# A change to a kernel

A Trainium2 kernel in raw Bass. Each change is traced through the code before it is run; then its result is given, and at the end why.

## The inputs

The reference program's inputs, by name, type and shape:

~~~text
L0_attn_x: float32 [8, 512, 256]
L0_attn_Wq: float32 [256, 256]
L0_attn_bq: float32 [256]
L0_attn_Wk: float32 [256, 256]
L0_attn_bk: float32 [256]
L0_attn_Wv: float32 [256, 256]
L0_attn_bv: float32 [256]
L0_attn_Wo: float32 [256, 256]
L0_attn_bo: float32 [256]
L0_ffn_w_gate: int32 [768, 256]
L0_ffn_w_up: int32 [768, 256]
L0_ffn_w_down: int32 [256, 768]
L1_attn_Wq: float32 [1024, 256]
L1_attn_Wk: float32 [1024, 256]
L1_attn_Wv: float32 [1024, 256]
L1_attn_Wo: float32 [256, 1024]
L1_ffn_W_r: float32 [256, 256]
L1_ffn_W_k: float32 [256, 256]
L1_ffn_W_v: float32 [256, 256]
L1_ffn_mu_r: float32 [256]
L1_ffn_mu_k: float32 [256]
~~~

## The kernel

This version passes the check below. Parts that the changes do not touch are left out, as marked.

~~~python
import numpy as np
import concourse.bass as bass
from concourse import mybir
from contextlib import ExitStack
F32 = mybir.dt.float32
F32R = mybir.dt.float32r
I32 = mybir.dt.int32
BF16 = mybir.dt.bfloat16
ALU = mybir.AluOpType
ACT = mybir.ActivationFunctionType
BATCH, T, D = 8, 512, 256
P = 128
NT = T // P
# ... lines 14 to 24 left out
NP1 = H1 // 2
# ... lines 26 to 31 left out
    def __init__(self, sem, per, before=0):
        self.sem, self.per, self.before = sem, per, before
    def at(self, i, n):
        return i * self.per + n + self.before
class Ring:
    def __init__(self, banks, full, free, before=0):
        self.banks, self.full, self.free = banks, full, free
        full.before, free.before = before, before + len(banks)
    def bank(self, n):
        return self.banks[n % len(self.banks)]
# ... lines 42 to 57 left out
def hold(nc, holder, ones):
    nc.gpsimd.tensor_tensor(holder, ones[:, 0:1], ones[:, 1:2], ALU.mult)
# ... lines 60 to 77 left out
class Weights:
# ... lines 79 to 90 left out
    def high(self, act, n):
        act.wait_ge(self.loaded[n % self.slots], 16 * (n // self.slots + 1))
        self.nc.scalar.activation(self.plan[n][1], self.raw(n), ACT.Copy).then_inc(self.high_done, 1)
# ... lines 94 to 97 left out
class Norm:
# ... lines 99 to 124 left out
    def apply(self, out, src, t):
        return self.nc.vector.tensor_scalar(out, src, self.mv[:, t, 0:1], self.rstd[:, t:t + 1],
                                            ALU.subtract, ALU.mult)
# ... lines 128 to 138 left out
def phase1(nc, block, ctx, memory, a, x_mid, tok, banks, ident, expo):
    def sb(name, shape, dt=F32):
        return memory.enter_context(nc.sbuf_tensor("l0_" + name, shape, dt))
    def sbr(name, shape, dt=F32):
        return memory.enter_context(nc.sbuf_tensor("l0_" + name, shape, dt, side="right"))
# ... lines 144 to 148 left out
    wo = [sbr("wo" + s, [P, NC, D], F32R) for s in ("_hi", "_lo")]
    wgu = [sbr("wgu" + s, [P, NC, 2 * HID], F32R) for s in ("_hi", "_lo")]
    wd = [sbr("wd" + s, [P, NM, D], F32R) for s in ("_hi", "_lo")]
    b_qkv = sb("b_qkv", [P, 3 * D])
    b_o = sbr("b_o", [P, D])
# ... lines 154 to 168 left out
    att = sbr("att", [P, NT, D])
    yT = [sbr("yT" + s, [P, NC, T], F32R) for s in ("_hi", "_lo")]
    xn = sbr("xn", [P, NT, D])
    x1 = sbr("x1", [P, NT, D])
    gated = sbr("gated", [P, 2, T])
    hid = sbr("hid", [P, 2, T])
# ... lines 175 to 178 left out
    norm_f = Norm(nc, sbr, sig, expo, "f", 3)
    with nc.sbuf_tensor("l0_staging", [P, 2 * NM, T], F32, side="right") as raw:
        pass
    hT = [sbr("hT" + s, [P, NM, T], F32R) for s in ("_hi", "_lo")]
# ... lines 183 to 204 left out
    for step in range(4):
        for j in range(4):
            scores = [("score", 2 * (step - 1) + j - 2, u) for u in range(UNITS)] if j >= 2 and step >= 1 else []
            heads += [("max", 4 * step + j)]
            heads += scores[0:3]
            heads += [("maxT", step - 1)] if j == 0 and step >= 1 else []
            heads += fill[4 * step + j]
            heads += [("pv", step - 2)] if j == 1 and step >= 2 else []
            heads += [("outT", step - 2)] if j == 3 and step >= 2 else []
            heads += scores[3:5]
    last = [[("score", p, u) for u in range(UNITS)] for p in (6, 7)]
    heads += [("maxT", 3), ("x_stats",), ("down", 0), ("pv", 2), ("x_norm",)]
    heads += last[0][0:3] + [("down", 1), ("outT", 2)] + last[0][3:5] + last[1][0:3] + [("down", 2)] + last[1][3:5]
    heads += [("down", 3), ("x2_stats",), ("pv", 3), ("outT", 3)]
# ... lines 219 to 221 left out
    order = front + heads + [("x_T", t) for t in range(NT)] + [("x2_norm",), ("loaded",)]
    ffn = {"att_T", "o", "o_stats", "o_norm", "x1_stats", "x1_norm", "x1_T", "gate", "up", "gated", "hidden", "hidden_parts", "down", "x2_stats", "x2_norm"}
    first = {"x_stats", "x_norm", "x_T"}
    loading = {"load", "loaded"}
    attention = {name for name, *_ in order} - ffn - first - loading
    def run(pieces, stages):
        for name, *k in order:
# ... lines 229 to 240 left out
    for name, *k in order:
        if name in ("x_T", "pv", "outT"):
# ... lines 243 to 256 left out
    ring_d = Ring(banks[0:3], sig("d_full", len(du)), sig("d_free", len(du)), before=NT)
# ... lines 258 to 301 left out
    def _(sp):
# ... lines 303 to 312 left out
        def next_x(i):
            sp.wait_ge(ring_d.full.sem, ring_d.arrived(i - 1, du["x_T", NT - 1]))
# ... lines 315 to 337 left out
    def _(pool):
# ... lines 339 to 355 left out
        def bias(i, t):
# ... lines 357 to 361 left out
            for e in range(2):
                s = sin[:, t, 8 * e:8 * e + 8].unsqueeze(1).broadcast_to([P, 2 * H0, 8])
                nc.gpsimd.tensor_tensor(r[:, :, e, :], x[:, :, 1 - e, :], s, ALU.mult).then_inc(rot_ready.sem, 1)
# ... lines 365 to 390 left out
    def _(act):
# ... lines 392 to 398 left out
        nc.scalar.activation(identr[:], ident[:], ACT.Copy).then_inc(identr_ready, 1)
        for b in range(len(ring_s.banks)):
            nc.scalar.activation(act_holder[:, b:b + 1], expo[:, 0:1], ACT.Copy).then_inc(ring_s.free.sem, 1)
        def x_T(i, t):
            n = du["x_T", t]
            act.wait_ge(ring_d.full.sem, ring_d.arrived(i - 1, n))
            nc.scalar.activation(xT[0][:, :, t * P:(t + 1) * P],
                                 ring_d.bank(n)[:, 0:NC * P].rearrange("p (c q) -> p c q", c=NC),
                                 ACT.Copy).then_inc(xT_hi.sem, 1)
        def qk(i, t):
            n = su["qk", t]
            act.wait_ge(ring_s.full.sem, ring_s.arrived(i, n))
            nc.scalar.activation(qkb[:, t, :], ring_s.bank(n), ACT.Copy).then_inc(ring_s.free.sem, 1)
        def v(i, b):
            n = su["v", b]
            act.wait_ge(ring_s.full.sem, ring_s.arrived(i, n))
            nc.scalar.activation(v0[:, 2 * b:2 * b + 2, :, 0:HD0].rearrange("p t h r -> p (t h) r"),
                                 ring_s.bank(n).rearrange("p (h r) -> p h r", r=HD0), ACT.Copy).then_inc(ring_s.free.sem, 1)
        def parts(i, t):
# ... lines 418 to 420 left out
            for k, (stack, step) in enumerate(((stackq, 2), (stackk, 1))):
                st = stack[:, t % 2, :].rearrange("p (h s r) -> p h s r", s=ROW0 // HD0, r=HD0)
                full = rop[:, t, k * D:(k + 1) * D].rearrange("p (h r) -> p h r", r=HD0)
                nc.scalar.activation(st[:, :, 0:step + 1:step, :],
                                     full.unsqueeze(2).broadcast_to([P, H0, 2, HD0]),
                                     ACT.Copy).then_inc(stack_hi.sem, 1)
        def stack(i, t):
            for k, dst in (("q", qT), ("k", kT)):
                for half in range(2):
                    n = su["stack", t, k, half]
                    act.wait_ge(ring_s.full.sem, ring_s.arrived(i, n))
                    nc.scalar.activation(dst[:, 4 * half:4 * half + 4, t * P:(t + 1) * P],
                                         ring_s.bank(n).rearrange("p (a b) -> p a b", b=P),
                                         ACT.Copy).then_inc(ring_s.free.sem, 1)
        def row_max(i, g):
            n = su["maxT", g]
            act.wait_ge(ring_s.full.sem, ring_s.arrived(i, n))
            nc.scalar.activation(maxT[:, g % 2, :], ring_s.bank(n)[0:4, :], ACT.Copy,
                                 scale=-1.0).then_inc(ring_s.free.sem, 1)
        def score(i, p, u):
            if u == 0 and p >= PSLOTS:
                act.wait_ge(ring_d.full.sem, ring_d.arrived(i, du["pv", (p - PSLOTS) // 2]))
# ... lines 443 to 446 left out
        def y_T(name):
            def high(i, c):
                n = eu[name, c]
                act.wait_ge(ring_e.full.sem, ring_e.arrived(i, n))
                nc.scalar.activation(yT[0][:, c, :], ring_e.bank(n), ACT.Copy).then_inc(yT_hi.sem, 1)
            return high
        def hidden_high(i, m):
            act.wait_ge(ring_e.free.sem, ring_e.free.at(i, eu["up", m] + 1))
            nc.scalar.activation(hT[0][:, m, :], hid[:, m % 2, :], ACT.Copy).then_inc(hid_hi.sem, 1)
# ... lines 456 to 462 left out
        program(act, {"load": lambda i, n: weights.high(act, n), "x_T": x_T, "qk": qk, "v": v, "parts": parts, "stack": stack, "maxT": row_max, "score": score,
                      "att_T": y_T("att_T"), "x1_T": y_T("x1_T"), "gate": gate, "hidden_parts": hidden_high})
    @block.vector
    def _(dve):
# ... lines 467 to 481 left out
        def x_T(i, t):
            n = du["x_T", t]
# ... lines 484 to 487 left out
        def bias(i, t):
# ... lines 489 to 492 left out
            nc.vector.tensor_tensor(rop[:, t, :].rearrange("p (h r) -> p h r", r=HD0),
                                    qkb[:, t, :].rearrange("p (h r) -> p h r", r=HD0),
                                    c16, ALU.mult).then_inc(rope_cos.sem, 1)
# ... lines 496 to 512 left out
        def pv(i, g):
            n = du["pv", g]
            dve.wait_ge(ring_d.full.sem, ring_d.arrived(i, n))
            nc.vector.tensor_copy(outT[:], ring_d.bank(n)).then_inc(ring_d.free.sem, 1)
        def out_T(i, g):
# ... lines 518 to 520 left out
            nc.vector.reciprocal(rden[:].unsqueeze(3), view[:, :, :, HD0:HD0 + 1]).then_inc(rden_ready.sem, 1)
            dve.wait_ge(rden_ready.sem, rden_ready.at(i, g + 1))
            dst = att[:, :, 64 * g:64 * g + 64].rearrange("p t (j r) -> p t j r", r=HD0)
            nc.vector.tensor_tensor(dst, view[:, :, :, 0:HD0], rden[:].unsqueeze(3).broadcast_to([P, NT, 4, HD0]),
                                    ALU.mult).then_inc(ring_d.free.sem, 1)
# ... lines 526 to 556 left out
        def gate(i, m):
            dve.wait_ge(th_ready.sem, th_ready.at(i, m + 1))
            nc.vector.scalar_tensor_tensor(out=gated[:, m % 2, :], in0=gated[:, m % 2, :], scalar=1.0,
                                           in1=ring_e.bank(eu["gate", m]), op0=ALU.add,
                                           op1=ALU.mult).then_inc(ring_e.free.sem, 1)
        def hidden(i, m):
# ... lines 563 to 567 left out
            nc.vector.tensor_tensor(hid[:, m % 2, :], ring_e.bank(n), gated[:, m % 2, :], ALU.mult).then_inc(ring_e.free.sem, 1)
# ... lines 569 to 577 left out
        program(dve, {
            "load": lambda i, n: weights.low(dve, n), "x_stats": x_stats, "x_norm": x_norm, "x_T": x_T, "bias": bias, "v_bias": v_bias, "rope": rope, "max": row_max, "pv": pv,
# ... lines 580 to 583 left out
    def _(pe):
# ... lines 585 to 587 left out
        def x_T(i, t):
            n = du["x_T", t]
# ... lines 590 to 594 left out
        def qk(i, t):
            n = su["qk", t]
            pe.wait_ge(ring_d.free.sem, ring_d.free.at(i - 1, du["x_T", t] + 1))
# ... lines 598 to 651 left out
        def pv(i, g):
            n = du["pv", g]
            pe.wait_ge(ring_d.free.sem, ring_d.claim(i, n))
            pe.wait_ge(masked.sem, masked.at(i, 3 * (2 * g + 2)))
            for kt in range(NT):
                for j in range(4):
                    h = 4 * g + j
                    u, c0, c1 = unit_cols(j // 2, kt)
                    last = nc.tensor.matmul(ring_d.bank(n)[32 * j:32 * j + 32, kt * P:T], v0[:, kt, h, :],
                                            probs[:, (2 * g + j % 2) % PSLOTS, u, c0:c1], start=(kt == 0),
                                            stop=(kt == NT - 1), tile_position=(0, 32 * j))
            last.then_inc(ring_d.full.sem, 1)
        def out_T(i, g):
            n = du["outT", g]
            pe.wait_ge(ring_d.free.sem, ring_d.claim(i, n))
            pe.wait_ge(ring_d.free.sem, ring_d.free.at(i, du["pv", g] + 1))
            for t in range(NT):
                last = nc.tensor.transpose(ring_d.bank(n)[:, t * P:(t + 1) * P], outT[:, t * P:(t + 1) * P], ident[:])
            last.then_inc(ring_d.full.sem, 1)
        def y_T(name, src):
            def transposes(i, c):
                n = eu[name, c]
                pe.wait_ge(ring_e.free.sem, ring_e.claim(i, n))
                if name == "att_T":
                    pe.wait_ge(ring_d.free.sem, ring_d.free.at(i, du["outT", 3] + 1))
                else:
                    pe.wait_ge(yn_ready.sem, yn_ready.at(i, NT))
                for t in range(NT):
                    last = nc.tensor.transpose(ring_e.bank(n)[:, t * P:(t + 1) * P], src[:, t, c * P:(c + 1) * P], ident[:])
                last.then_inc(ring_e.full.sem, 1)
            return transposes
        def o(i, b):
            n = eu["o", b]
            pe.wait_ge(ring_e.free.sem, ring_e.claim(i, n))
            pe.wait_ge(ring_e.free.sem, ring_e.free.at(i, eu["att_T", NC - 1] + 1))
            for t in (2 * b, 2 * b + 1):
                last = token_major(nc, ring_e.bank(n)[:, (t % 2) * D:(t % 2 + 1) * D], yT, wo, t, slice(0, D), NC)
            last.then_inc(ring_e.full.sem, 1)
        def hidden_half(name, k):
            def products(i, m):
                n = eu[name, m]
                if name == "gate" and m == 0:
                    pe.wait_ge(ring_e.free.sem, ring_e.free.at(i, eu["x1_T", NC - 1] + 1))
                else:
                    pe.wait_ge(ring_e.free.sem, ring_e.claim(i, n))
                cols = slice(k * HID + m * P, k * HID + (m + 1) * P)
                width_major(nc, ring_e.bank(n), yT, wgu, cols, NC).then_inc(ring_e.full.sem, 1)
            return products
        def down(i, t):
            n = eu["down", t // 2]
            if t == 0:
                pe.wait_ge(hid_split.sem, hid_split.at(i, NM))
            if t % 2 == 0:
                pe.wait_ge(ring_e.free.sem, ring_e.claim(i, n))
            last = token_major(nc, ring_e.bank(n)[:, (t % 2) * D:(t % 2 + 1) * D], hT, wd, t, slice(0, D), NM)
            if t % 2:
                last.then_inc(ring_e.full.sem, 1)
        program(pe, {"loaded": lambda i: pe.wait_ge(weights.low_done, len(plan)), "x_T": x_T, "qk": qk, "v": v, "stack": stack, "max": row_max, "maxT": max_T, "score": score, "pv": pv,
                     "outT": out_T, "att_T": y_T("att_T", att), "x1_T": y_T("x1_T", xn), "o": o, "gate": hidden_half("gate", 0),
                     "up": hidden_half("up", 1), "down": down})
    return [piece for piece in order if piece[0] in ffn], tail_pieces
def phase2(nc, block, ctx, memory, a, x_mid, tok, banks, ident, expo, tail):
    def sb(name, shape, dt=F32):
        return memory.enter_context(nc.sbuf_tensor("l1_" + name, shape, dt))
    def sbr(name, shape, dt=F32):
        return memory.enter_context(nc.sbuf_tensor("l1_" + name, shape, dt, side="right"))
    def sem(name):
        return ctx.enter_context(nc.semaphore("l1_" + name))
    def sig(name, per):
        return Signal(sem(name), per)
    wq = [sb("wq" + s, [P, NC, F1], F32R) for s in ("_hi", "_lo")]
    wk = [sb("wk" + s, [P, NC, F1], F32R) for s in ("_hi", "_lo")]
    wv = [sb("wv" + s, [P, NC, F1], F32R) for s in ("_hi", "_lo")]
    wo = [sb("wo" + s, [P, NP1, D], F32R) for s in ("_hi", "_lo")]
    wrkv = [sb("wrkv" + s, [P, NC, 3 * D], F32R) for s in ("_hi", "_lo")]
    mu = sb("mu", [P, 2, NC])
    xin = sb("xin", [P, NT, D])
    xT = [sb("xT" + s, [P, NC, T], F32R) for s in ("_hi", "_lo")]
    qs = sbr("qs", [P, 2, 2, T], F32R)
    ks = sbr("ks", [P, 2, 2, T], F32R)
    kl = sbr("kl", [P, 2, 2, T], F32R)
    v1 = sbr("v1", [P, NT, H1, HD1])
# ... lines 734 to 740 stand in the diff
    xs = sbr("xs", [P, NC, T + 1])
    dx = sbr("dx", [P, NC, T])
    mix = sbr("mix", [P, 2, T])
    mixk = [sbr("mixk" + s, [P, NC, T], F32R) for s in ("_hi", "_lo")]
    with ExitStack() as shared:
        mixr = [shared.enter_context(nc.sbuf_tensor("l1_mixr" + s, [P, NC, T], F32R, side="right")) for s in ("_hi", "_lo")]
    kact = [sbr("kact" + s, [P, NC, T], F32R) for s in ("_hi", "_lo")]
    sig_r = sbr("sig_r", [P, NT, D])
    relu = dx
    pool_holder = sb("pool_holder", [P, NP1])
    dve_holder = sb("dve_holder", [P, len(banks)])
    act_holder = sb("act_holder", [P, len(banks)])
    norm_x = Norm(nc, sb, sig, expo, "x", 1)
    norm_f = Norm(nc, sb, sig, expo, "f", 3)
    flat = probs[:].rearrange("p a b c -> p (a b c)")
    staging = [flat[:, s * F1:(s + 1) * F1] for s in range(2 * UNITS * BANK // F1)]
    values = [("v", t, b) for t in range(NT) for b in range(2)]
    order = [("den_last",)] + values[0:1] + [("pv_last",)] + values[1:2] + [("q", 0)] + values[2:3] + [("k", 0)] + values[3:4]
    order += [("att_last",)] + values[4:6] + [("o_last",)] + [("o_stats",)]
    early = {3: [("x3_T", 0)], 6: [("r", 1)]}
    fill = {1: values[7:8] + [("o_norm",), ("x3_stats",)], 2: [("x3_norm",)], 3: [("x3_T", 1), ("mix", 0)], 4: [("mix", 1)],
            5: [("r", 0), ("x_stats",)], 6: [("key", 0), ("x_norm",)], 7: [("key", 1)]}
    for step in range(1, NP1 + 1):
        scores = [("score", step - 1, u) for u in range(UNITS)]
        projected = [("q", step), ("k", step)] if step < NP1 else []
# ... lines 766 to 779 stand in the diff
    attention = {name for name, *_ in order} - mixing - first
    def run(pieces, stages):
        for name, *k in order:
            for names, i in stages:
                if name in names and name in pieces:
                    pieces[name](i, *k)
    tail_order, tail_pieces = tail
    high = lambda *numbers: [("high", n) for n in numbers]
    low = lambda *numbers: [("low", n) for n in numbers]
    between = {("att_T", NC - 1): [("credit",)] + high(0, 1, 2, 3, 4), ("x1_T", 0): low(0), ("x1_T", NC - 1): low(1) + high(5, 6),
               ("hidden_parts", 0): low(2), ("hidden_parts", 1): low(3) + high(7), ("hidden_parts", 2): low(4) + high(8),
               ("hidden_parts", 3): low(5) + high(9), ("hidden_parts", 4): [("x_stats",)] + high(10),
               ("hidden_parts", 5): [("constants",), ("x_norm",)], ("down", 0): low(6, 7) + [("x_T", t) for t in range(NT)],
               ("down", 1): low(8, 9, 10) + high(11, 12, 13) + low(11, 12, 13) + high(14, 15) + low(14, 15)}
    def program(eng, pieces):
        for name, *k in tail_order:
            if name in tail_pieces[eng.engine]:
                tail_pieces[eng.engine][name](BATCH - 1, *k)
            for added, *k in between.get((name, *k), []):
                if added in pieces:
                    pieces[added](0, *k)
        if "ready" in pieces:
            pieces["ready"]()
        run(pieces, [(first, 1), (attention, 0)])
        with eng.Fori(1, BATCH - 1) as i:
            run(pieces, [(first, i + 1), (attention, i), (mixing, i - 1)])
        run(pieces, [(attention, BATCH - 1), (mixing, BATCH - 2)])
        run(pieces, [(mixing, BATCH - 1)])
    du = uses([u for u in order if u[0] in ("x_T", "q", "k", "pv", "den")] + [("den", NP1 - 1), ("pv", NP1 - 1)])
    s_uses = [u for u in order if u[0] in ("v", "score", "x3_T", "r", "key", "out")]
    s_uses += [("none",)] * (-len(s_uses) % 3)
    su = uses(s_uses)
    ou = uses([("o", 0), ("o", 1)])
    ring_d = Ring(banks[0:3], sig("d_full", len(du)), sig("d_free", len(du)), before=NT + 2)
    def skipped(i, name, k):
        if not isinstance(i, int):
            return 0
        return {(0, "x_T", NT - 1): 2, (BATCH - 1, "pv", NP1 - 2): NT}.get((i, name, k), 0)
    ring_s = Ring(banks[3:6], sig("s_full", len(s_uses)), sig("s_free", len(s_uses)))
    def counted(j, *use):
        count = 1
        following = [(j, name) for name, *_ in s_uses[su[use] + 1:]]
        if isinstance(j, int):
            following += [(j + 1, name) for name, *_ in s_uses]
        for it, name in following:
            if name == "none" or isinstance(it, int) and name in {0: mixing, BATCH: attention}.get(it, ()):
                count += 1
            else:
                break
        return count
    ring_o = Ring(banks[6:8], sig("o_full", len(ou)), sig("o_free", len(ou)))
    x_loaded = sig("x_loaded", 16)
    res_loaded = sig("res_loaded", 16)
    x_stored = sig("x_stored", 16)
    xn_ready = sig("xn_ready", NT)
    xT_hi = sig("xT_hi", NT)
    yn_ready = sig("yn_ready", NT)
    x3_ready = sig("x3_ready", 1)
    x4_ready = sig("x4_ready", 1)
    proj_hi = sig("proj_hi", 4 * NP1)
    k_twice = sig("k_twice", 2 * NP1)
    exped = sig("exped", 2 * NP1)
    masked = sig("masked", 3 * NP1)
    summed = sig("summed", 3 * NP1)
    attT_hi = sig("attT_hi", NP1)
    att_split = sig("att_split", NP1)
    att_used = sig("att_used", NP1 - 2)
    normed = sig("normed", NT // 2 + NT)
    dx_ready = sig("dx_ready", NC)
    mix_ready = sig("mix_ready", 2 * NC)
    mix_hi = sig("mix_hi", 2 * NC)
    mix_split = sig("mix_split", 2 * NC)
    gated = sig("gated", 2)
    sq_ready = sig("sq_ready", NC)
    kact_hi = sig("kact_hi", NC)
    kact_split = sig("kact_split", NC)
    c_loaded = sem("c_loaded")
    consts = sem("consts")
    plan = []
    for name, dst in (("wv1", wv), ("wq1", wq), ("wk1", wk), ("wrkv", wrkv)):
        for c in range(NC):
            plan.append((a[name][c * P:(c + 1) * P, :], dst[0][:, c, :], dst[1][:, c, :], False))
    for c in range(NP1):
        plan.append((a["wo1"][c * P:(c + 1) * P, :], wo[0][:, c, :], wo[1][:, c, :], False))
    weights = Weights(nc, sem, plan, staging)
    @block.sync
    def _(sp):
        tail_pieces[sp.engine]["attended"]()
        sp.dma_start(xin[:], tok(x_mid, 0)).then_inc(x_loaded.sem, 16)
        for n in range(len(plan)):
            weights.load(sp, n)
        tail_pieces[sp.engine]["store"]()
        tail_pieces[sp.engine]["stored"]()
        def next_x(i):
            sp.wait_ge(ring_d.full.sem, ring_d.arrived(i - 1, du["x_T", NT - 1]))
            sp.dma_start(xin[:], tok(x_mid, i + 1)).then_inc(x_loaded.sem, 16)
        def store(i):
            sp.wait_ge(x4_ready.sem, x4_ready.at(i, 1))
            sp.dma_start(tok(a["out"], i), x3[:]).then_inc(x_stored.sem, 16)
        def residual(i, first=False):
            if not first:
                sp.wait_ge(x_stored.sem, x_stored.at(i, 0))
            sp.dma_start(x3[:], tok(x_mid, i)).then_inc(res_loaded.sem, 16)
        next_x(0)
        residual(0, first=True)
        with sp.Fori(1, BATCH - 1) as i:
            next_x(i)
            store(i - 1)
            residual(i)
        store(BATCH - 2)
        residual(BATCH - 1)
        store(BATCH - 1)
        sp.wait_ge(x_stored.sem, x_stored.at(BATCH, 0))
    @block.gpsimd
    def _(pool):
        def score(i, p, u):
            if u == UNITS - 1:
                pool.wait_ge(exped.sem, exped.at(i, 2 * p + 2))
                hold(nc, pool_holder[:, p:p + 1], expo)
                mask_pair(pool, nc, probs[:, p % 2, :, :], masked)
                tile0, tile1 = probs[:, p % 2, 0:3:2, P:T], probs[:, p % 2, 1:4:2, 0:T - P]
                tile2 = probs[:, p % 2, 4, :].rearrange("p (e q) -> p e q", e=2)
                tile3 = probs[:, p % 2, 1:4:2, T - P:T]
                total = keysum[:, p % 2, :, :]
                if p >= 2:
                    pool.wait_ge(ring_d.full.sem, ring_d.arrived(i, du["den", p - 2]))
                pool.wait_ge(masked.sem, masked.at(i, 3 * p + 3))
                nc.gpsimd.tensor_tensor(total, tile0, tile1, ALU.add).then_inc(summed.sem, 1)
                pool.wait_ge(summed.sem, summed.at(i, 3 * p + 1))
                nc.gpsimd.tensor_tensor(total[:, :, P:3 * P], total[:, :, P:3 * P], tile2, ALU.add).then_inc(summed.sem, 1)
                pool.wait_ge(summed.sem, summed.at(i, 3 * p + 2))
# ... lines 911 to 917 stand in the diff
                pool.wait_ge(mix_hi.sem, mix_hi.at(i, 2 * c + k + 1))
                nc.gpsimd.tensor_tensor(dst[1][:, c, :], mix[:, k, :], dst[0][:, c, :].bitcast(F32),
                                        ALU.subtract).then_inc(mix_split.sem, 1)
        def key(i, c):
            pool.wait_ge(kact_hi.sem, kact_hi.at(i, c + 1))
            nc.gpsimd.tensor_tensor(kact[1][:, c, :], relu[:, c, :], kact[0][:, c, :].bitcast(F32),
                                    ALU.subtract).then_inc(kact_split.sem, 1)
        def constants(i):
            tail_pieces[pool.engine]["hidden_done"]()
            nc.gpsimd.memset(ones[:], 1.0).then_inc(consts, 1)
            nc.gpsimd.memset(kl[:].bitcast(F32), 0.0).then_inc(consts, 1)
            nc.gpsimd.memset(xs[:, :, 0:1], 0.0).then_inc(consts, 1)
        program(pool, {
            "constants": constants, "x_stats": lambda i: norm_x.gpsimd(pool, i, 0), "score": score, "att": att_low,
            "att_last": lambda i: att_low(i, NP1 - 1),
            "o_stats": lambda i: norm_f.gpsimd(pool, i, 0), "x3_stats": lambda i: norm_f.gpsimd(pool, i, 1),
            "mix": mixed, "kact": key, "x4_stats": lambda i: norm_f.gpsimd(pool, i, 2)})
    @block.scalar
    def _(act):
        def credit(i):
            act.dma_start(mu[:], a["mu"]).then_inc(c_loaded, 16)
            for b in range(len(ring_s.banks)):
                nc.scalar.activation(act_holder[:, b:b + 1], expo[:, 0:1], ACT.Copy).then_inc(ring_s.free.sem, 1)
        def x_T(i, t):
            n = du["x_T", t]
            act.wait_ge(ring_d.full.sem, ring_d.arrived(i - 1, n))
            nc.scalar.activation(xT[0][:, :, t * P:(t + 1) * P],
                                 ring_d.bank(n)[:, 0:NC * P].rearrange("p (c q) -> p c q", c=NC),
                                 ACT.Copy).then_inc(xT_hi.sem, 1)
        def v(i, t, b):
            n = su["v", t, b]
            act.wait_ge(ring_s.full.sem, ring_s.arrived(i, n))
            nc.scalar.activation(v1[:, t, 8 * b:8 * b + 8, 0:HD1], ring_s.bank(n).rearrange("p (h r) -> p h r", r=HD1),
                                 ACT.Copy).then_inc(ring_s.free.sem, counted(i, "v", t, b))
        def projected(name, dst):
            def high(i, p):
                n = du[name, p]
                act.wait_ge(ring_d.full.sem, ring_d.arrived(i, n))
                for e in range(2):
                    half = slice(64 * e, 64 * e + 64)
                    nc.scalar.activation(dst[half, p % 2, e, :], ring_d.bank(n)[half, :], ACT.Copy).then_inc(proj_hi.sem, 1)
            return high
        def score(i, p, u):
            if u == 0 and p >= 2:
                act.wait_ge(ring_d.full.sem, ring_d.arrived(i, du["pv", p - 2]))
            n = su["score", p, u]
            act.wait_ge(ring_s.full.sem, ring_s.arrived(i, n))
            nc.scalar.activation(probs[:, p % 2, u, :], ring_s.bank(n), ACT.Tanh,
                                 scale=HD1 ** -0.5 / CLAMP).then_inc(ring_s.free.sem, counted(i, "score", p, u))
            if u >= UNITS - 2:
                part = probs[:, p % 2, 0:3, :] if u == UNITS - 2 else probs[:, p % 2, 3:5, :]
                act.wait_ge(ring_s.free.sem, ring_s.free.at(i, su["score", p, 2 if u == UNITS - 2 else u] + 1))
                nc.scalar.activation(part, part, ACT.Exp, scale=CLAMP).then_inc(exped.sem, 1)
        def att_high(i, p):
# ... lines 972 to 978 stand in the diff
                nc.scalar.activation(dst[0][:, c, :], mix[:, k, :], ACT.Copy).then_inc(mix_hi.sem, 1)
        def receptance(i, b):
            n = su["r", b]
            act.wait_ge(ring_s.full.sem, ring_s.arrived(i + 1, n))
            nc.scalar.activation(sig_r[:, 2 * b:2 * b + 2, :].rearrange("p t d -> p (t d)"), ring_s.bank(n), ACT.Tanh,
                                 scale=0.5).then_inc(ring_s.free.sem, counted(i + 1, "r", b))
        def x3_T(i, c):
            n = su["x3_T", c]
            act.wait_ge(ring_s.full.sem, ring_s.arrived(i + 1, n))
            nc.scalar.activation(xs[:, c, 1:T + 1], ring_s.bank(n), ACT.Copy).then_inc(ring_s.free.sem, counted(i + 1, "x3_T", c))
        def out(i, b):
            n = su["out", b]
            act.wait_ge(ring_s.full.sem, ring_s.arrived(i + 1, n))
            nc.scalar.activation(mix[:, b, :], ring_s.bank(n), ACT.Copy).then_inc(ring_s.free.sem, counted(i + 1, "out", b))
        def relu_key(i, c):
            n = su["key", c]
            act.wait_ge(ring_s.full.sem, ring_s.arrived(i + 1, n))
            nc.scalar.activation(relu[:, c, :], ring_s.bank(n), ACT.Relu).then_inc(ring_s.free.sem, counted(i + 1, "key", c))
        def key(i, c):
            act.wait_ge(sq_ready.sem, sq_ready.at(i, c + 1))
            nc.scalar.activation(kact[0][:, c, :], relu[:, c, :], ACT.Copy).then_inc(kact_hi.sem, 1)
        program(act, {"credit": credit, "high": lambda i, n: weights.high(act, n), "x_T": x_T, "v": v, "q": projected("q", qs), "k": projected("k", ks), "score": score, "att": att_high,
                      "att_last": lambda i: att_high(i, NP1 - 1),
                      "x3_T": x3_T, "mix": mixed, "r": receptance, "key": relu_key, "kact": key, "out": out})
    @block.vector
    def _(dve):
        def credit(i):
            for b, ring in enumerate((ring_d, ring_d, ring_d, ring_o, ring_o)):
                nc.vector.memset(dve_holder[:, b:b + 1], 0.0).then_inc(ring.free.sem, 1)
        def ready():
            dve.wait_ge(c_loaded, 16)
            dve.wait_ge(consts, 3)
        def x_stats(i):
            dve.wait_ge(x_loaded.sem, x_loaded.at(i, 16))
            norm_x.statistics(dve, i, 0, lambda t: xin[:, t, :], EPS)
        def x_norm(i):
            dve.wait_ge(norm_x.rstd_ready.sem, norm_x.rstd_ready.at(i, 1))
            for t in range(NT):
                norm_x.apply(xin[:, t, :], xin[:, t, :], t).then_inc(xn_ready.sem, 1)
        def x_T(i, t):
            n = du["x_T", t]
            dve.wait_ge(xT_hi.sem, xT_hi.at(i, t + 1))
            cols = slice(t * P, (t + 1) * P)
            nc.vector.tensor_tensor(xT[1][:, :, cols], ring_d.bank(n)[:, 0:NC * P].rearrange("p (c q) -> p c q", c=NC),
                                    xT[0][:, :, cols].bitcast(F32), ALU.subtract).then_inc(ring_d.free.sem, 1 + skipped(i, "x_T", t))
        def q(i, p):
            n, slot = du["q", p], p % 2
            dve.wait_ge(proj_hi.sem, proj_hi.at(i, 4 * p + 2))
            for e in range(2):
                half, other = slice(64 * e, 64 * e + 64), slice(64 - 64 * e, 128 - 64 * e)
                low = nc.vector.tensor_tensor(qs[other, slot, e, :], ring_d.bank(n)[half, :], qs[half, slot, e, :].bitcast(F32),
                                              ALU.subtract)
            low.then_inc(ring_d.free.sem, 1)
        def k(i, p):
            n, slot = du["k", p], p % 2
            halves = [(slice(64 * e, 64 * e + 64), slice(64 - 64 * e, 128 - 64 * e)) for e in range(2)]
            dve.wait_ge(proj_hi.sem, proj_hi.at(i, 4 * p + 4))
            for e, (half, other) in enumerate(halves):
                low = nc.vector.tensor_tensor(kl[half, slot, e, :], ring_d.bank(n)[half, :], ks[half, slot, e, :].bitcast(F32),
                                              ALU.subtract)
            low.then_inc(ring_d.free.sem, 1)
            for e, (half, other) in enumerate(halves):
# ... lines 1041 to 1055 stand in the diff
            norm_f.statistics(dve, i, 0, o_half, EPS)
        def o_norm(i):
            dve.wait_ge(norm_f.rstd_ready.sem, norm_f.rstd_ready.at(i, 1))
            for t in range(NT):
                norm_f.apply(xn[:, t, :], o_half(t), t).then_inc((normed, ring_o.free)[t % 2].sem, 1)
            dve.wait_ge(res_loaded.sem, res_loaded.at(i, 16))
            dve.wait_ge(normed.sem, normed.at(i, NT // 2))
            dve.wait_ge(ring_o.free.sem, ring_o.free.at(i, 2))
            nc.vector.tensor_tensor(x3[:], x3[:], xn[:], ALU.add).then_inc(x3_ready.sem, 1)
        def x3_stats(i):
            dve.wait_ge(x3_ready.sem, x3_ready.at(i, 1))
            norm_f.statistics(dve, i, 1, lambda t: x3[:, t, :], EPS)
        def x3_norm(i):
            dve.wait_ge(norm_f.rstd_ready.sem, norm_f.rstd_ready.at(i, 2))
            for t in range(NT):
                norm_f.apply(xn[:, t, :], x3[:, t, :], t).then_inc(yn_ready.sem, 1)
        def mixed(i, c):
            dve.wait_ge(ring_s.free.sem, ring_s.free.at(i + 1, su["x3_T", c] + 1))
            nc.vector.tensor_tensor(dx[:, c, :], xs[:, c, 1:T + 1], xs[:, c, 0:T], ALU.subtract).then_inc(dx_ready.sem, 1)
            dve.wait_ge(dx_ready.sem, dx_ready.at(i, c + 1))
            if c >= 1:
                dve.wait_ge(mix_split.sem, mix_split.at(i, 2 * c))
            for k in range(2):
                nc.vector.scalar_tensor_tensor(out=mix[:, k, :], in0=dx[:, c, :], scalar=mu[:, k, c:c + 1],
                                               in1=xs[:, c, 0:T], op0=ALU.mult, op1=ALU.add).then_inc(mix_ready.sem, 1)
        def key(i, c):
            dve.wait_ge(ring_s.free.sem, ring_s.free.at(i + 1, su["key", c] + 1))
            nc.vector.tensor_tensor(relu[:, c, :], relu[:, c, :], relu[:, c, :], ALU.mult).then_inc(sq_ready.sem, 1)
        def out(i, b):
            dve.wait_ge(ring_s.free.sem, ring_s.free.at(i + 1, su["out", b] + 1))
            nc.vector.scalar_tensor_tensor(out=xn[:, 2 * b:2 * b + 2, :].rearrange("p t d -> p (t d)"),
                                           in0=sig_r[:, 2 * b:2 * b + 2, :].rearrange("p t d -> p (t d)"), scalar=1.0,
                                           in1=mix[:, b, :], op0=ALU.add, op1=ALU.mult).then_inc(gated.sem, 1)
        def x4_stats(i):
            dve.wait_ge(gated.sem, gated.at(i, 2))
            norm_f.statistics(dve, i, 2, lambda t: xn[:, t, :], 4 * EPS)
        def x4_norm(i):
            dve.wait_ge(norm_f.rstd_ready.sem, norm_f.rstd_ready.at(i, 3))
            for t in range(NT):
                norm_f.apply(xn[:, t, :], xn[:, t, :], t).then_inc(normed.sem, 1)
            dve.wait_ge(normed.sem, normed.at(i, NT // 2 + NT))
            nc.vector.tensor_tensor(x3[:], x3[:], xn[:], ALU.add).then_inc(x4_ready.sem, 1)
        program(dve, {"credit": credit, "ready": ready, "low": lambda i, n: weights.low(dve, n), "x_stats": x_stats, "x_norm": x_norm, "x_T": x_T, "q": q, "k": k, "den": den, "den_last": lambda i: den(i, NP1 - 1),
                      "pv": pv, "pv_last": lambda i: pv(i, NP1 - 1), "o_stats": o_stats, "o_norm": o_norm, "x3_stats": x3_stats, "x3_norm": x3_norm,
                      "mix": mixed, "key": key, "out": out, "x4_stats": x4_stats, "x4_norm": x4_norm})
    @block.tensor
    def _(pe):
        def ready():
            pe.wait_ge(consts, 3)
            pe.wait_ge(weights.low_done, len(plan))
        def x_T(i, t):
            n = du["x_T", t]
            pe.wait_ge(ring_d.free.sem, ring_d.claim(i - 1, n))
            pe.wait_ge(xn_ready.sem, xn_ready.at(i, t + 1))
            for c in range(NC):
                last = nc.tensor.transpose(ring_d.bank(n)[:, c * P:(c + 1) * P], xin[:, t, c * P:(c + 1) * P], ident[:])
            last.then_inc(ring_d.full.sem, 1 + skipped(i, "x_T", t))
        def v(i, t, b):
            n = su["v", t, b]
            if n == 0:
                pe.wait_ge(ring_d.free.sem, ring_d.free.at(i - 1, du["x_T", NT - 1] + 1))
            pe.wait_ge(ring_s.free.sem, ring_s.claim(i, n))
            token_major(nc, ring_s.bank(n), xT, wv, t, slice(b * BANK, (b + 1) * BANK), NC).then_inc(ring_s.full.sem, counted(i, "v", t, b))
        def projected(name, w):
            def products(i, p):
                n = du[name, p]
                pe.wait_ge(ring_d.free.sem, ring_d.claim(i, n))
                width_major(nc, ring_d.bank(n), xT, w, slice(p * P, (p + 1) * P), NC).then_inc(ring_d.full.sem, 1)
            return products
        def score(i, p, u):
            slot, n = p % 2, su["score", p, u]
            if u == 0:
                pe.wait_ge(k_twice.sem, k_twice.at(i, 2 * p + 2))
            pe.wait_ge(ring_s.free.sem, ring_s.claim(i, n))
            for e in range(2):
                for kt in range(NT):
                    unit, c0, c1 = unit_cols(e, kt)
                    if unit == u:
                        bank = ring_s.bank(n)[:, c0:c1]
                        nc.tensor.matmul(bank, ks[:, slot, e, kt * P:(kt + 1) * P], qs[:, slot, e, kt * P:T],
# ... lines 1136 to 1139 left out
        def pv(i, p):
            n = du["pv", p]
# ... lines 1142 to 1149 left out
            last.then_inc(ring_d.full.sem, 1 + skipped(i, "pv", p))
# ... lines 1151 to 1160 left out
        def o(i, p):
            if p == 0:
                pe.wait_ge(ring_o.free.sem, ring_o.claim(i, 1))
            pe.wait_ge(att_split.sem, att_split.at(i, p + 1))
            for t in range(NT):
                terms = split_terms(*attT, *wo)
                for k, (l, r) in enumerate(terms):
                    ends = p == NP1 - 1 and t % 2 == 1 and k == len(terms) - 1
# ... lines 1169 to 1173 left out
            if p < NP1 - 2:
# ... lines 1175 to 1195 left out
        program(pe, {"ready": ready, "x_T": x_T, "v": v, "q": projected("q", wq), "k": projected("k", wk), "score": score, "pv": pv,
                     "den": den, "pv_last": lambda i: pv(i, NP1 - 1), "den_last": lambda i: den(i, NP1 - 1),
                     "o": o, "o_last": lambda i: o(i, NP1 - 1), "x3_T": x3_T, "key": key,
# ... lines 1199 to 1224 left out
~~~

## The check

Each version is built for the chip and then run in the instruction-level simulator with its race detector on. The run must end, and the outputs must be finite and agree with the reference within bounds. A version can fail by a data race, a semaphore race, a deadlock, NaN or inf, wrong values, a read of memory that it has not written, or a refusal by the build. The simulator fills memory that was never written with NaN and refuses most reads of bytes that still belong to an earlier tile. The race detector takes semaphore waits and drains, with what follows from them, as order. Queue order serves between TensorE's matmuls and transposes, except in the row-tile case below; on another engine it does not order a compute instruction's write after an earlier compute instruction's read, whatever the distance. It also counts as data races, when nothing orders them, two engines on one PSUM bank and 32-partition quadrant, reads included; two matmuls from different row tiles of one tiling mode into one bank and quadrant; and two Pool instructions in which different Q7 cores both read or both write the same 16 partitions, the cores being counted from each operand's start partition. A wait on an engine's compute instruction covers its earlier compute instructions. Most reads of SBUF or PSUM bytes last written under another tensor's name are refused, padding included.

## Change 1, to the kernel above

~~~diff
--- before.py
+++ after.py
@@ -734,7 +734,7 @@
     ones = sb("ones", [P, HD1])
     probs = sb("probs", [P, 2, UNITS, BANK])
     keysum = sbr("keysum", [P, 2, 2, T - P])
-    att = sbr("att", [P, T])
+    att = (sbr("att0", [P, T]), sb("att1", [P, T]))
     attT = [sbr("attT" + s, [P, 2, T], F32R) for s in ("_hi", "_lo")]
     xn = sbr("xn", [P, NT, D])
     x3 = sbr("x3", [P, NT, D])
@@ -766,14 +766,14 @@
         order += scores[0:2] + projected[0:1] + scores[2:4]
         order += [("kact", step - 7)] if step >= 7 else []
         order += [("att", step - 3)] if step >= 3 else []
-        order += [("o", step - 4)] if 4 <= step < NP1 else []
+        order += [("o", step - 4)] if step >= 4 else []
         order += early.get(step, [])
         order += projected[1:2] + (values[6:7] if step == 1 else []) + scores[4:5]
         order += fill.get(step, [])
         order += [("den", step - 2)] if step >= 2 else []
+        order += [("pv", step - 2)] if step >= 2 else []
         order += [("out", 0)] if step == NP1 else []
-        order += [("pv", step - 2)] if step >= 2 else []
-    order += [("o", NP1 - 4), ("o", NP1 - 3), ("out", 1), ("att", NP1 - 2)] + [("x_T", t) for t in range(NT)]
+    order += [("att", NP1 - 2), ("out", 1), ("x_T", 0), ("x_T", 1), ("x_T", 2), ("o", NP1 - 3), ("x_T", 3)]
     order += [("o", NP1 - 2), ("x4_stats",), ("x4_norm",)]
     mixing = {"pv_last", "den_last", "att_last", "o_last", "o_stats", "o_norm", "x3_stats", "x3_norm", "x3_T", "mix", "r", "key", "kact", "out", "x4_stats", "x4_norm"}
     first = {"x_stats", "x_norm", "x_T"}
@@ -911,7 +911,7 @@
                 nc.gpsimd.tensor_tensor(total[:, :, 2 * P:3 * P], total[:, :, 2 * P:3 * P], tile3, ALU.add).then_inc(summed.sem, 1)
         def att_low(i, p):
             pool.wait_ge(attT_hi.sem, attT_hi.at(i, p + 1))
-            nc.gpsimd.tensor_tensor(attT[1][:, p % 2, :], att[:], attT[0][:, p % 2, :].bitcast(F32),
+            nc.gpsimd.tensor_tensor(attT[1][:, p % 2, :], att[p % 2][:], attT[0][:, p % 2, :].bitcast(F32),
                                     ALU.subtract).then_inc(att_split.sem, 1)
         def mixed(i, c):
             for k, dst in enumerate((mixr, mixk)):
@@ -972,7 +972,7 @@
             act.wait_ge(ring_d.free.sem, ring_d.free.at(i, du["pv", p] + 1))
             if p >= 2:
                 act.wait_ge(att_used.sem, att_used.at(i, p - 1))
-            nc.scalar.activation(attT[0][:, p % 2, :], att[:], ACT.Copy).then_inc(attT_hi.sem, 1)
+            nc.scalar.activation(attT[0][:, p % 2, :], att[p % 2][:], ACT.Copy).then_inc(attT_hi.sem, 1)
         def mixed(i, c):
             for k, dst in enumerate((mixr, mixk)):
                 act.wait_ge(mix_ready.sem, mix_ready.at(i, 2 * c + k + 1))
@@ -1041,15 +1041,15 @@
                 nc.vector.tensor_copy(ks[other, slot, e, :], ks[half, slot, e, :].bitcast(F32)).then_inc(k_twice.sem, 1)
         def den(i, p):
             n = du["den", p]
-            if p >= 1:
-                dve.wait_ge(att_split.sem, att_split.at(i, p))
+            if p >= 2:
+                dve.wait_ge(att_split.sem, att_split.at(i, p - 1))
             dve.wait_ge(ring_d.full.sem, ring_d.arrived(i, n))
-            nc.vector.reciprocal(att[:], ring_d.bank(n)).then_inc(ring_d.free.sem, 1)
+            nc.vector.reciprocal(att[p % 2][:], ring_d.bank(n)).then_inc(ring_d.free.sem, 1)
         def pv(i, p):
             n = du["pv", p]
             dve.wait_ge(ring_d.free.sem, ring_d.free.at(i, n))
             dve.wait_ge(ring_d.full.sem, ring_d.arrived(i, n))
-            nc.vector.tensor_tensor(att[:], att[:], ring_d.bank(n), ALU.mult).then_inc(ring_d.free.sem, 1 + skipped(i, "pv", p))
+            nc.vector.tensor_tensor(att[p % 2][:], att[p % 2][:], ring_d.bank(n), ALU.mult).then_inc(ring_d.free.sem, 1 + skipped(i, "pv", p))
         o_half = lambda t: ring_o.bank(t // 2)[:, (t % 2) * D:(t % 2 + 1) * D]
         def o_stats(i):
             dve.wait_ge(ring_o.full.sem, ring_o.arrived(i, 1))
~~~

### Trace

1. The hunks, in order.
 - Buffers: `att` (one [P, T] tile, right side) becomes `att0` (right) and `att1` (left), 2048 bytes each per partition.
 - Order: `("o", 4)` moves into step 8; `("pv", 6)` goes before `("out", 0)`; the tail becomes att 6, out 1, x_T 0 to 2, o 5, x_T 3, o 6.
 - Pool `att_low` and ACT `att_high` index `att[p % 2]`.
 - DVE `den` waits on `att_split.at(i, p - 1)` from p = 2 on, formerly `at(i, p)` from p = 1 on. `den` and `pv` write `att[p % 2]`.

2. Constants. `half = slice(64 * e, ...)` and the 8-head, 512-column copies in `v` give HD1 = 64, and two 512-column halves give H1 = 16, so NP1 = 8. Five units of 512 columns fit `probs[:, p % 2, 3:5, :]`, NC = 2 and NT = 4.

3. Space in phase 2, in bytes per partition.
 - Left: wq, wk, wv 49152; wo 16384; wrkv 12288; mu 16; xin 4096; xT 8192; ones 256; probs 20480; holders 96. Sum 110960.
 - Right: qs, ks, kl 24576; v1 16384; keysum 6144; att0 2048; attT 8192; xn and x3 8192; xs 4104; dx and mix 8192; mixk 8192; kact 8192 (over mixr); sig_r 4096. Sum 98312.
 - With att1: 110960 + 98312 + 2048 = 211320. The Trainium skill gives about 208 KiB usable on trn2. The roughly 1,500 left must hold `ident` (about 512 if fp32), `expo` and two Norms, whose lines are left out. A Norm holding bn statistics, `mv` and `rstd` for four tiles would be a few hundred bytes at most. It looks as if it fits, but the margin is small and not fully provable.

4. Does moving the left side up by 2048 bytes run into phase 1 tiles still live in the tail? The holders and Norms now end somewhat above 113008. If NM = 6, as `("hidden_parts", 5)` just before `("down", 0)` suggests, the printed right side of phase 1 is wo 4096, wgu 24576, wd 12288, b_o 1024, att 4096, yT 8192, xn, x1, gated and hid 16384, hT 24576: 95232, so it begins near 117760. A gap of roughly 4 KB remains before unseen tiles. No overlap is shown. `att1` itself is first written by `den` in phase 2, long after the tail.

5. Is every write of `att[p % 2]` after the earlier reads of that slot? Within an iteration, p = 2: `dve.wait_ge(att_split.sem, att_split.at(i, p - 1))` asks for one increment, that of `att_low(0)`. That one waited on `attT_hi.at(i, 1)`, so ACT's read in `att_high(0)` is also done, and it in turn waited for `pv(0)`. Slot 0 is free. Middle, p = 5: four increments, the last by `att_low(3)`, slot 1. Last, p = 7, run as `den_last` in the next trip: six increments, the last by `att_low(5)`, slot 1; `att_low(6)` may still be reading slot 0, a different tile. Closed.

6. p = 0 and 1 carry no wait; p = 1 had one before. Who orders `den(i, 0)` after the slot-0 readers of (i-1, 6), and `den(i, 1)` after those of (i-1, 7)? In trip i the order runs `den_last, pv_last, att_last, o_last, o_stats`, all before step 2, where `den(i, 0)` stands. DVE's `o_stats` waits on `ring_o.full` for i-1, which ends with `o(7)` (`ends = p == NP1 - 1 ...`), and each `o(p)` waited on `att_split.at(i, p + 1)`. PE's o 6 and o 7 thus follow `att_low(6)` and `att_low(7)`. Both slots are free. In iteration 0 there is no earlier reader. Closed by the `o_stats` wait.

7. `pv(i, p)` reads `att[p % 2]` just written by the reciprocal on DVE. The Trainium skill says the DRAIN does not make that safe without a semaphore. The wait `ring_d.free.at(i, n)` needs n uses freed, and den p must be use n-1. Swapping `out` and `pv` leaves den and pv adjacent in `du`, which omits `out`; den 7 and pv 7 are appended together. Closed.

8. Ring numbering. `du` still ends den 6, pv 6, x_T 0 to 3, den 7, pv 7. `s_uses` keeps out 0, out 1 in order, so `counted` and padding stand. The `skipped` sums are untouched.

9. attT: may `att(6)`, now ahead of o 5, overwrite slot 0 too early? ACT waits `att_used.at(i, 5)`, the fifth increment, from o 4; o 4 read slot 0. o 5 reads slot 1. `att_last` (p = 7) waits for six, from o 5. o 6 gives no increment, being excluded by `if p < NP1 - 2`, and its slot is next written by `att_high(i+1, 0)`, which follows `o_stats` through DVE's `pv(i+1, 0)`. Closed.

10. Cycles among the waits at the end of a trip.
 - PE at step 8: o 4 needs five `att_split`, from `att_low(4)` of step 7, whose `att_high(4)` needs o 2. Then den 6, pv 6, out 0.
 - DVE den 6 needs five `att_split`, the same `att_low(4)`; pv 6 follows. DVE out 0 now stands after it and needs only ACT's out 0.
 - ACT: att 5 needs o 3 and pv 5, both in step 7; out 0 needs PE's out 0; att 6 needs DVE pv 6 and o 4. DVE's pv 6 no longer stands behind its out 0. Then out 1 and x_T.
 - PE x_T 0, 1, 2 claim the banks of pv 5, den 6, pv 6. o 5 needs `att_low(5)`. x_T 3 claims x_T 0's bank, freed by DVE after `xT_hi`; neither waits on o 5. o 6 needs `att_low(6)`, which follows ACT's att 6.
 - DVE's out 1 needs ACT's out 1, which follows att 6, which needs pv 6 already behind on DVE.
 No cycle. In the last iteration x_T drops out and the same edges remain.

11. PE interleaving: x_T writes banks 0 to 2 and o writes banks 6 and 7, so a transpose between o groups clears no `has_written` bits of theirs. The start flags of o are in lines left out, but they are unchanged and the order o 0 to o 7 is kept. `att_split`, `att_used` and `ring_d.free` keep one incrementing engine each. New operands are full-partition fp32 tiles, legal for DVE, ACT and Pool.

12. Weighing. The riskiest new access is `den(i, 1)` writing `att1` with no `att_split` wait, closed by `o_stats` waiting on `ring_o.full` before it in DVE's order. The remaining doubt is space, about 1 KB of margin with some tiles unseen, and after that the shifted left side against phase 1's tail. The forecast is a pass.

Verdict before the run: it passes the check (chance of passing: 85 in 100).

### Result

The version passed the check.

## Why change 1 passed

A near version failed with a data race:

~~~text
RaceCondition: Single-core race (core 0)
READ(l0_hT_hi) without proper synchronization with prior op WRITE(l1_xs) which is Pool instruction #491, but this READ is only synchronized with Pool instructions through #488.
Prior Instruction I-5019 :  PL Memset out=[dt.float32@l1_xs_set:[[1026, 128], [513, 2]]] mode=Const constant=0  update:S[l1_consts]++1
Current Instruction I-7746 :  PE Matmult out=[dt.float32@psum_set+3584:[[4096, 128], [1, 256]]] in=[dt.float32r@l0_wd_hi_set+1280:[[1536, 128], [1, 256]], dt.float32r@l0_hT_hi_set+2816:[[3072, 128], [1, 128]]] start_tensor_calc=False stop_tensor_calc=False tile_size=(128, 128) tile_position=(0, 0) 
~~~

From that version to this one (the hunks that bear on the fault; 4 others are left out):

~~~diff
--- before.py
+++ after.py
@@ -735,5 +735,5 @@
     probs = sb("probs", [P, 2, UNITS, BANK])
     keysum = sbr("keysum", [P, 2, 2, T - P])
-    att = sbr("att", [P, 2, T])
+    att = (sbr("att0", [P, T]), sb("att1", [P, T]))
     attT = [sbr("attT" + s, [P, 2, T], F32R) for s in ("_hi", "_lo")]
     xn = sbr("xn", [P, NT, D])
~~~

The easiest place to break lies outside the attention loop. Phase 2's right-side tiles are laid over phase 1's. While phase 1's tail still runs, Pool's `constants` waits only for `hidden_done` and then does `memset(xs[:, :, 0:1], 0.0)`. PE's `down` may still be reading `hT`.

Counted from the right edge with the printed tiles, `xs` spans bytes 65536 to 69640 in the passing kernel. `hid` spans 66560 to 70656 and `hT_hi` starts at 70656 or further. The memset therefore falls clear of `hT`, on tiles finished by then.

The line `att = (sbr("att0", [P, T]), sb("att1", [P, T]))` keeps this. `att0` has the old 2048 bytes on the right, so `xs` stays put, and the second buffer goes to the left.

The near version's `sbr("att", [P, 2, T])` pushes `xs` 2048 bytes down, to 67584 to 71688, over the end of `hT_hi`. Its message names exactly that pair: the Pool memset I-5019, incrementing `l1_consts`, against the `down` matmul I-7746 reading `l0_hT_hi` at +2816, that is m = 5, tokens 256 to 383. PE was synchronized with Pool only through #488; the memset is #491.

The rule, from the code and message: bytes reused across phases need a wait covering the old tile's last reader.

On a chip. No chip run of this version is shown, and a pass in the simulator leaves that open.

The trace in hindsight. The forecast was right. Steps 5 to 7 and 10 decided it: slot reuse, the den-to-pv order and the absence of a cycle, all confirmed by recount. The gap is in step 4, which tested only the shifted left side and never said that the right side stays in place because `att0` keeps 2048 bytes; that is the risk the near version met. Steps 3 and 4 rested on left-out tiles. NM = 6 was a guess; the message's `hT_hi` row of 3072 elements (6 × 512) confirms it. The pass settles two open doubts for the simulator: the space fits, and the moved holders and Norms meet no live tile.

To carry over. When a change grows a tile on a side whose addresses overlay a phase still finishing, recompute where each later tile on that side lands. Check that its first write waits for the last reader of the old tile underneath.
